# A change to a kernel

A Trainium2 kernel in Tile for eight cores. Each change is traced through the code before it is run; then its result is given, and at the end why.

## The inputs

From the reference program:

~~~python
kernel_name = 'mk_macaron_d1_jaxref_r4_d8c627'
~~~

The reference program's inputs, by name, type and shape, before any split over the cores:

~~~text
L0_attn_resid: bfloat16 [4, 1024, 512]
L0_attn_norm_w: bfloat16 [512]
L0_attn_W_skip: bfloat16 [512, 1024]
L0_attn_W_in: bfloat16 [512, 1024]
L0_attn_conv_w: bfloat16 [4, 1, 1024]
L0_attn_conv_b: bfloat16 [1024]
L0_attn_W_delta_1: bfloat16 [1024, 128]
L0_attn_W_delta_2: bfloat16 [128, 1024]
L0_attn_b_delta_2: bfloat16 [1024]
L0_attn_W_B: bfloat16 [1024, 16]
L0_attn_W_C: bfloat16 [1024, 16]
L0_attn_A_log: bfloat16 [1024, 16]
L0_attn_W_D: bfloat16 [1024]
L0_attn_W_out: bfloat16 [1024, 512]
L0_ffn_W_up: bfloat16 [2048, 512]
L0_ffn_W_gate: bfloat16 [2048, 512]
L0_ffn_W_down: bfloat16 [512, 2048]
~~~

## The kernel

This version passes the check below.

~~~python
import numpy as np
import concourse.bass as bass
from concourse import mybir
bf = mybir.dt.bfloat16
f32 = mybir.dt.float32
A = mybir.AluOpType
AF = mybir.ActivationFunctionType
AX = mybir.AxisListType
RG = [list(range(8))]
mybir_sbuf = bass.MemoryType.SB
AB = ("core_a", "core_b")
ABH = ("core_a", "core_b", "hbm")
CHUNKS = [(0, 256), (256, 256), (512, 256), (768, 256)]
NE = 4
NS = 16
CLAG = 1
LAG = 4
START = 2
TURNS = 2
SLACK = 0.3
QUEUE = 2.0
BIAS = 0.8
HB = 6
NA = 5
AHEAD = 4
def input_shard_spec():
    return {
        "L0_attn_resid": (AB, None, None),
        "L0_attn_W_skip": (None, "hbm"),
        "L0_attn_W_in": (None, "hbm"),
        "L0_attn_conv_w": (None, None, "hbm"),
        "L0_attn_conv_b": ("hbm",),
        "L0_attn_W_delta_1": ("hbm", None),
        "L0_attn_W_delta_2": (None, "hbm"),
        "L0_attn_b_delta_2": ("hbm",),
        "L0_attn_W_B": ("hbm", None),
        "L0_attn_W_C": ("hbm", None),
        "L0_attn_A_log": ("hbm", None),
        "L0_attn_W_D": ("hbm",),
        "L0_attn_W_out": ("hbm", None),
        "L0_ffn_W_up": (ABH, None),
        "L0_ffn_W_gate": (ABH, None),
        "L0_ffn_W_down": (None, ABH),
    }
class Plan:
    def __init__(self):
        self.written, self.read, self.free, self.last = {}, {}, {}, 0.0
        self.slots, self.links = {}, 0.0
    def done_with(self, name, eng=None):
        if name.startswith("dB"):
            return 0.0
        return max([0.0] + [t for d in (self.written, self.read) for e, t in d.get(name, {}).items() if e is not eng])
    def ready(self, name, eng=None):
        return max([0.0] + [t - (0.07 if e is eng else 0.0) for e, t in self.written.get(name, {}).items()])
    def psum(self, pool, tag, bufs):
        def tile(shape, dtype, name, tag=tag):
            t = pool.tile(shape, dtype, name=name, tag=tag)
            used = self.slots.setdefault(tag, [])
            new = t[:].tensor.name
            if len(used) >= bufs:
                used.sort(key=self.done_with)
                self.free[new] = self.done_with(used.pop(0))
            used.append(new)
            return t
        return tile
TABLE = {AF.Exp: 0, AF.Tanh: 0, AF.Softplus: 1}
class Planned:
    def __init__(self, plan, eng, cost):
        self.plan, self.eng, self.cost, self.t, self.table = plan, eng, cost, 0.0, 0
    def __getattr__(self, name):
        f = getattr(self.eng, name)
        def issue(*args, **kw):
            plan = self.plan
            aps = [a for a in (*args, *kw.values()) if isinstance(a, bass.AP)]
            dst = kw["out"] if "out" in kw else args[0]
            srcs = [a for a in aps if a is not dst]
            cols = 1
            for d in dst.shape[1:]:
                cols *= d
            new = dst.tensor.name
            begin = max([self.t, plan.free.get(new, 0.0), plan.done_with(new, self)] + [plan.ready(a.tensor.name, self) for a in srcs])
            end = begin + self.cost(name, cols, dst, srcs)
            if name == "activation" and args[2] in TABLE and TABLE[args[2]] != self.table:
                self.table = TABLE[args[2]]
                end += 1.28
            self.t = end
            plan.written.setdefault(new, {})[self] = end + 0.17
            for a in srcs:
                plan.read.setdefault(a.tensor.name, {})[self] = end + 0.1
            plan.last = max(plan.last, end + 0.17)
            return f(*args, **kw)
        return issue
def vector_cost(name, cols, dst, srcs):
    if name == "tensor_tensor_scan":
        return 0.05 + 0.00208 * cols
    fast = all(a.space == mybir_sbuf and a.dtype == bf for a in (dst, *srcs) if a.shape[-1] > 1)
    if fast and name in ("tensor_tensor", "tensor_copy", "tensor_scalar"):
        return 0.06 + (0.00052 if name == "tensor_tensor" else 0.0004 if name == "tensor_scalar" else 0.00026) * cols
    if name == "tensor_reduce" and cols == 1:
        return 1.13
    if name == "bn_stats":
        return 0.6
    return 0.06 + 0.00105 * cols
def scalar_cost(name, cols, dst, srcs):
    return (0.06 if name == "copy" else 0.18) + 0.00082 * cols
def gpsimd_cost(name, cols, dst, srcs):
    return 0.15 + 0.00195 * cols
def tensor_cost(name, cols, dst, srcs):
    return 0.01 + 0.00044 * cols if name == "matmul" else 0.107
def kernel(tc, ins, outs):
    nc = tc.nc
    plan = Plan()
    V, G = Planned(plan, nc.vector, vector_cost), Planned(plan, nc.gpsimd, gpsimd_cost)
    S, P = Planned(plan, nc.scalar, scalar_cost), Planned(plan, nc.tensor, tensor_cost)
    out = outs[0]
    E = mybir.EngineType
    with (
        tc.sbuf_pool(name="const", bufs=1) as cp,
        tc.sbuf_pool(name="work", bufs=2) as wp,
        tc.sbuf_pool(name="hp", bufs=3) as hp,
        tc.psum_pool(name="ps", bufs=4) as ps,
        tc.psum_pool(name="psb", bufs=3) as psb,
        tc.psum_pool(name="psy", bufs=1) as psy,
        tc.manual_schedule(engines={E.PE, E.Activation, E.DVE, E.Pool}),
    ):
        psw = plan.psum(ps, "w", 4)
        psu = plan.psum(psb, "ub", 3)
        psp = plan.psum(psy, "y", 1)
        def arrival(t):
            plan.last = max(plan.last, plan.ready(t[:].tensor.name))
        def warm(until):
            k = int((until - P.t) / 0.44)
            if k > 0:
                spare = psu([128, 512], f32, name="spare", tag="ub")
                for _ in range(k):
                    P.matmul(spare[:], ident[:], ident[:].unsqueeze(1).broadcast_to([128, 4, 128]), start=True, stop=True)
                P.t = until
        def exchange_time(dst, src):
            cols = 1
            for d in src.shape[1:]:
                cols *= d
            G.t = max(G.t, plan.ready(src.tensor.name)) + 0.1
            plan.links = max(plan.links, G.t + 0.5) + 0.0057 * cols
            plan.written.setdefault(dst.tensor.name, {})["links"] = plan.links + 0.65
        def allgather(dst, src):
            exchange_time(dst, src)
            with tc.collective(replica_groups=RG, shared_outs=[dst], sems=1) as cc:
                inc = cc.remote_dma_broadcast_einops(
                    dst, src, remote_sem=cc.sems[0], repeat="R p f -> S p R f")
                cc.wait_inc(cc.sems[0], inc, acquire=[dst])
        ta = wp.tile([128, 8, 512], bf, name="ta", tag="rv", bufs=2)
        tb = wp.tile([128, 8, 512], bf, name="tb", tag="rv", bufs=2)
        tq1 = wp.tile([128, 2048], bf, name="tq1", tag="dB", bufs=4)
        tq2 = wp.tile([128, 2048], bf, name="tq2", tag="dB", bufs=4)
        wu = ta[:, 0:2, :]
        wg = ta[:, 2:4, :]
        wd = ta[:, 4:6, :].rearrange("p a (b e) -> p (a b) e", e=256)
        junk = ta[:, 6:8, :].rearrange("p a d -> p (a d)")
        nc.sync.dma_start(out=wu, in_=ins["L0_ffn_W_up"].rearrange("(a p) d -> p a d", p=128))
        nc.scalar.dma_start(out=wg, in_=ins["L0_ffn_W_gate"].rearrange("(a p) d -> p a d", p=128))
        nc.sync.dma_start(out=wd, in_=ins["L0_ffn_W_down"].rearrange("(a p) e -> p a e", p=128))
        alog = cp.tile([128, 4, 16], bf, name="alog")
        cbm = cp.tile([128, 512], bf, name="cbm")
        G.memset(cbm[:], 0.0)
        vrow = wp.tile([8, 512], bf, name="vrow", tag="yg", bufs=2)
        def small_loads():
            nc.sync.dma_start(out=vrow[0:4, :], in_=ins["L0_attn_conv_w"].rearrange("k o e -> k (o e)"))
            nc.sync.dma_start(out=vrow[4:5, :], in_=ins["L0_attn_conv_b"][:].unsqueeze(0))
            nc.sync.dma_start(out=vrow[5:6, :], in_=ins["L0_attn_b_delta_2"][:].unsqueeze(0))
            nc.sync.dma_start(out=vrow[6:7, :], in_=ins["L0_attn_W_D"][:].unsqueeze(0))
            nc.sync.dma_start(out=vrow[7:8, :], in_=ins["L0_attn_norm_w"][:].unsqueeze(0))
            nc.sync.dma_start(out=cbm[0:1, :], in_=ins["L0_attn_conv_b"][:].unsqueeze(0))
            nc.sync.dma_start(out=alog[:], in_=ins["L0_attn_A_log"].rearrange("(a p) e -> p a e", p=128))
        par_sp = nc.sync.partition_id() % 2
        xs = []
        resid = ins["L0_attn_resid"]
        for c, (st, L) in enumerate(CHUNKS):
            T = L // 2
            xc = cp.tile([128, 512], bf, name=f"x{c}")
            nc.sync.dma_start(
                out=xc[0:T, :], in_=resid[0, st:st + L, :].rearrange("(j t) d -> j t d", j=2)[bass.ds(par_sp, 1), :, :].rearrange("j t d -> (j t) d"))
            xs.append(xc)
            if c == 1:
                small_loads()
        pb_v = (nc.vector.partition_id() // 2) * 2
        mate_v = pb_v + (nc.vector.partition_id() + 1) % 2
        mine_pe = nc.tensor.partition_id() % 2
        other_pe = (nc.tensor.partition_id() + 1) % 2
        ident = cp.tile([128, 128], bf, name="ident")
        idn = nc.inline_tensor(np.eye(128, dtype=np.float32))
        nc.gpsimd.dma_start(out=ident[:], in_=idn[:])
        ones = cp.tile([128, 128], f32, name="ones")
        G.memset(ones[:], 1.0)
        negh = cp.tile([128, 2], f32, name="negh")
        G.memset(negh[:], -0.5)
        onesb = cp.tile([128, 1], bf, name="onesb")
        bcp = cp.tile([128, 2, 128], bf, name="bcp")
        abuf = [cp.tile([128, 512], f32, name=f"a{i}") for i in range(NA)]
        G.memset(onesb[:], 1.0)
        G.memset(bcp[:], 0.0)
        for at in abuf:
            G.memset(at[:], 0.0)
        for t, at in [(ta, 2.7), (ident, 4.7)] + [(x, 4.4 + 0.4 * i) for i, x in enumerate(xs)]:
            plan.written[t[:].tensor.name] = {"load": at}
        G.t, S.t = 2.0, 4.3
        stats = cp.tile([128, 3], f32, name="stats")
        V.tensor_reduce(out=stats[:, 0:1], in_=wu.rearrange("p a d -> p (a d)"), op=A.add, axis=AX.X, apply_absolute_value=True)
        S.activation(junk, wg.rearrange("p a d -> p (a d)"), AF.Abs, accum_out=stats[:, 1:2])
        V.tensor_reduce(out=stats[:, 2:3], in_=wd.rearrange("p a d -> p (a d)"), op=A.add, axis=AX.X, apply_absolute_value=True)
        stall = cp.tile([128, 8, 3], f32, name="stall")
        allgather(stall[:], stats[:])
        win = cp.tile([128, 4, 512], bf, name="win")
        w1 = cp.tile([128, 4, 128], bf, name="w1")
        wbc = cp.tile([128, 4, 32], bf, name="wbc")
        def early_loads():
            nc.scalar.dma_start(out=win[:], in_=ins["L0_attn_W_in"].rearrange("(a p) e -> p a e", p=128))
            nc.scalar.dma_start(out=w1[:], in_=ins["L0_attn_W_delta_1"].rearrange("(a p) e -> p a e", p=128))
        raws = []
        for iw, (w, na, nb) in enumerate(((wu, 2, 4), (wg, 2, 4), (wd, 4, 2))):
            pt = psw([128, 1024], bf, name="pt", tag="w")
            for b_ in range(nb):
                for a_ in range(na):
                    k_ = b_ * na + a_ if iw == 2 else a_ * nb + b_
                    P.transpose(pt[:, k_ * 128:(k_ + 1) * 128], w[:, a_, b_ * 128:(b_ + 1) * 128], ident[:])
            raw = tb[:, iw * 2:iw * 2 + 2, :].rearrange("p a d -> p (a d)")
            S.copy(raw, pt[:])
            raws.append(raw)
            if iw == 1:
                early_loads()
        tot = cp.tile([128, 3], f32, name="tot")
        scl = cp.tile([128, 3], f32, name="scl")
        thr = cp.tile([128, 3], f32, name="thr")
        nthr = cp.tile([128, 3], f32, name="nthr")
        fs = cp.tile([128, 1], f32, name="fs")
        def scales():
            pst = psw([128, 24], f32, name="pst", tag="w")
            P.matmul(pst[:], ones[:], stall[:].rearrange("p r k -> p (r k)"), start=True, stop=True)
            V.tensor_reduce(out=tot[:], in_=pst[:].rearrange("p (r k) -> p k r", k=3), op=A.add, axis=AX.X)
            V.tensor_scalar(out=scl[:], in0=tot[:], scalar1=1.0 / (2048 * 512), scalar2=1e-8, op0=A.mult, op1=A.add)
            V.tensor_scalar(out=thr[:], in0=scl[:], scalar1=0.5, scalar2=None, op0=A.mult)
            V.tensor_scalar(out=nthr[:], in0=scl[:], scalar1=-0.5, scalar2=None, op0=A.mult)
        def folded_scales():
            V.tensor_scalar(out=fs[:], in0=scl[:, 0:1], scalar1=scl[:, 1:2], scalar2=0.25, op0=A.mult, op1=A.mult)
            V.tensor_scalar(out=fs[:], in0=fs[:], scalar1=scl[:, 2:3], scalar2=None, op0=A.mult)
            V.tensor_scalar(out=sgu[:], in0=scl[:, 0:1], scalar1=0.5, scalar2=None, op0=A.mult)
        sgu = cp.tile([128, 1], f32, name="sgu")
        q1 = tq1[:]
        q2 = tq2[:, 0:1024]
        wq1 = [[cp.tile([128, 8, 512], bf, name=f"wq1{a_}{k}") for k in range(2)] for a_ in range(2)]
        wq2 = [cp.tile([128, 8, 512], bf, name=f"wq2{a_}") for a_ in range(2)]
        def quant(dst, src, tmp, k):
            V.tensor_scalar(out=tmp, in0=src, scalar1=nthr[:, k:k + 1], scalar2=None, op0=A.is_lt)
            V.scalar_tensor_tensor(out=dst, in0=src, scalar=thr[:, k:k + 1], in1=tmp, op0=A.is_gt, op1=A.subtract)
        def quantized_weights(then):
            dsts = [wq1[a_][k] for a_ in range(2) for k in range(2)] + wq2
            with tc.collective(replica_groups=RG, shared_outs=[d[:] for d in dsts], sems=6) as cc:
                incs = []
                for i, d in enumerate(dsts):
                    if i == 2:
                        then()
                    if i < 4:
                        a_, k = i // 2, i % 2
                        src = q1[:, i * 512:(i + 1) * 512]
                        quant(src, raws[k][:, a_ * 512:(a_ + 1) * 512], (junk, tq2[:, 1024:2048])[k][:, a_ * 512:(a_ + 1) * 512], k)
                    else:
                        a_ = i - 4
                        src = q2[:, a_ * 512:(a_ + 1) * 512]
                        quant(src, raws[2][:, a_ * 512:(a_ + 1) * 512], tb[:, 6 + a_, :], 2)
                    exchange_time(d[:], src)
                    incs.append(cc.remote_dma_broadcast_einops(d[:], src, remote_sem=cc.sems[i], repeat="R p f -> S p R f"))
                for sem, inc, d in zip(cc.sems, incs, dsts):
                    cc.wait_inc(sem, inc, acquire=[d[:]])
        vt = cp.tile([128, 4, 8], f32, name="vt")
        wsk = cp.tile([128, 4, 512], bf, name="wsk")
        w2 = cp.tile([128, 512], bf, name="w2")
        wout = cp.tile([128, 4, 512], bf, name="wout")
        A3 = cp.tile([128, 4, 16], f32, name="A3")
        dgw = cp.tile([128, 4, 4, 128], bf, name="dgw")
        dgD = cp.tile([128, 4, 128], bf, name="dgD")
        wD = cp.tile([128, 4], f32, name="wD")
        hst = cp.tile([128, 4, 16], bf, name="hst")
        def columns():
            pv = psw([128, 4, 8], bf, name="pv", tag="w")
            for a_ in range(4):
                P.transpose(pv[:, a_, :], vrow[:, a_ * 128:(a_ + 1) * 128], ident[0:8, 0:8])
            S.copy(vt[:], pv[:])
            S.activation(A3[:], alog[:], AF.Exp)
        def diagonals():
            V.tensor_scalar(out=wD[:], in0=vt[:, :, 6], scalar1=0.5, scalar2=None, op0=A.mult)
            for et in range(NE):
                for k in range(4):
                    V.tensor_scalar(out=dgw[:, et, k, :], in0=ident[:], scalar1=vt[:, et, k:k + 1], scalar2=None, op0=A.mult)
                V.tensor_scalar(out=dgD[:, et, :], in0=ident[:], scalar1=wD[:, et:et + 1], scalar2=None, op0=A.mult)
            V.tensor_scalar(out=A3[:], in0=A3[:], scalar1=-1.0, scalar2=None, op0=A.mult)
        def late_loads():
            nc.scalar.dma_start(out=wbc[:, :, 0:16], in_=ins["L0_attn_W_B"].rearrange("(a p) e -> p a e", p=128))
            nc.scalar.dma_start(out=wbc[:, :, 16:32], in_=ins["L0_attn_W_C"].rearrange("(a p) e -> p a e", p=128))
            nc.scalar.dma_start(out=wsk[:], in_=ins["L0_attn_W_skip"].rearrange("(a p) e -> p a e", p=128))
            nc.scalar.dma_start(out=w2[:], in_=ins["L0_attn_W_delta_2"][:, :])
            nc.scalar.dma_start(out=wout[:], in_=ins["L0_attn_W_out"].rearrange("(a p) e -> p a e", p=128))
        def scale_in():
            for a_ in range(4):
                V.tensor_scalar(out=win[:, a_, :], in0=win[:, a_, :], scalar1=vt[:, a_, 7:8], scalar2=None, op0=A.mult)
            G.tensor_scalar(out=w1[:], in0=w1[:], scalar1=0.5, scalar2=None, op0=A.mult)
            G.tensor_scalar(out=wbc[:, :, 0:16], in0=wbc[:, :, 0:16], scalar1=0.5, scalar2=None, op0=A.mult)
            G.tensor_scalar(out=wbc[:, :, 16:32], in0=wbc[:, :, 16:32], scalar1=0.25, scalar2=None, op0=A.mult)
        def scale_skip():
            for a_ in range(4):
                V.tensor_scalar(out=wsk[:, a_, :], in0=wsk[:, a_, :], scalar1=vt[:, a_, 7:8], scalar2=None, op0=A.mult)
        def stats_of(x, T, both=False):
            bs = wp.tile([128, 6], f32, name="bs", tag="bs")
            V.bn_stats(bs[:T], x)
            mv = wp.tile([128, 8], f32, name="mv", tag="mv")
            V.bn_aggr(mv[:T, 0:2], bs[:T])
            V.tensor_scalar(out=mv[:T, 2:3], in0=mv[:T, 1:2], scalar1=1e-5, scalar2=None, op0=A.add)
            if both:
                V.tensor_scalar(out=mv[:T, 3:4], in0=mv[:T, 1:2], scalar1=1.0 + 1e-5, scalar2=1e-10, op0=A.mult, op1=A.add)
            k = 2 if both else 1
            rs = wp.tile([128, 4], f32, name="rs", tag="rs")
            G.tensor_tensor(out=rs[:T, 0:k], in0=mv[:T, 2:2 + k], in1=negh[:T, 0:k], op=A.pow)
            return mv, rs
        def minus_mean(mv, rs, T):
            G.tensor_scalar(out=rs[:T, 2:3], in0=mv[:T, 0:1], scalar1=rs[:T, 0:1], scalar2=-1.0, op0=A.mult, op1=A.mult)
        def transposed(xn, dst, T):
            pt = psw([128, 4, 128], bf, name="ptx", tag="w")
            for k in range(4):
                P.transpose(pt[:, k, 0:T], xn[:T, k * 128:(k + 1) * 128], ident[0:T, 0:T])
            yield
            S.copy(dst.rearrange("p (k t) -> p k t", k=4), pt[:, :, 0:T])
            yield
        busy = []
        def ffn(x, res, T, spare=False, early=False, quick=False, first=False, halves=1, store=None):
            xn = wp.tile([128, 512], bf, name="xn", tag="xn")
            mv, rs = stats_of(x[:T], T)
            if not quick:
                minus_mean(mv, rs, T)
            yield
            if quick:
                V.tensor_scalar(out=xn[:T], in0=x[:T], scalar1=mv[:T, 0:1], scalar2=rs[:T, 0:1], op0=A.subtract, op1=A.mult)
            else:
                S.activation(xn[:T], x[:T], AF.Identity, scale=rs[:T, 0:1], bias=rs[:T, 2:3])
            yield
            if spare:
                hid = wp.tile([128, 16, 128], bf, name="hid", tag="cr", bufs=2)
            else:
                hid = wp.tile([128, 16, 128], bf, name="hid", tag="hid", bufs=1)
            def needs(t):
                if first:
                    plan.last = 0.01
                arrival(t)
            bank, tag = (psu, "ub") if spare else (psw, "w")
            W, gn = 512, 512 // T
            xT = wp.tile([128, 512], bf, name="xT", tag="xT")
            yield from transposed(xn, xT[:, 0:4 * T], T)
            needs(wq1[0][0])
            while not early and busy:
                yield
            busy.append(1)
            def mm(g, k, pp):
                for i in range(gn):
                    mt = g * gn + i
                    for dk in range(4):
                        P.matmul(pp[:, i * T:(i + 1) * T], wq1[mt // 8][k][:, mt % 8, dk * 128:(dk + 1) * 128], xT[:, dk * T:(dk + 1) * T], start=(dk == 0), stop=(dk == 3))
            relay = not early and not quick
            def relayed(prev):
                gg = wp.tile([128, 512], bf, name="gg", tag="gg", bufs=2)
                S.copy(gg[:, 0:W], prev[2][:, 0:W])
                prev[2] = gg
            def combine(g, th, pu, pg):
                vv = wp.tile([128, 512], bf, name="vv", tag="vv")
                V.scalar_tensor_tensor(out=vv[:, 0:W], in0=th[:, 0:W], scalar=1.0, in1=pu[:, 0:W], op0=A.add, op1=A.mult)
                V.tensor_tensor(out=hid[:, g * gn:(g + 1) * gn, 0:T], in0=vv[:, 0:W].rearrange("p (m t) -> p m t", t=T),
                                in1=pg[:, 0:W].rearrange("p (m t) -> p m t", t=T), op=A.mult)
            prev = None
            for g in range(16 // gn):
                if prev and not relay:
                    combine(g - 1, *prev)
                    if early:
                        yield
                if first and g == 0:
                    warm(plan.ready(wq1[0][0][:].tensor.name))
                pu = bank([128, 512], f32, name="pu", tag=tag)
                mm(g, 0, pu)
                needs(wq1[g * gn // 8][1])
                yield
                if prev and relay:
                    relayed(prev)
                th = wp.tile([128, 512], bf, name="th", tag="th")
                S.activation(th[:, 0:W], pu[:, 0:W], AF.Tanh, scale=sgu[:])
                if prev and relay:
                    combine(g - 1, *prev)
                pg = bank([128, 512], f32, name="pg", tag=tag)
                mm(g, 1, pg)
                needs(wq2[0] if g + 1 == 16 // gn else wq1[(g + 1) * gn // 8][0])
                yield
                prev = [th, pu, pg]
            if relay:
                relayed(prev)
                yield
            combine(16 // gn - 1, *prev)
            pd = bank([128, 512], f32, name="pd", tag=tag)
            for half in range(halves):
                cols = slice(half * 512 // halves, (half + 1) * 512 // halves)
                for mt in range(16):
                    P.matmul(pd[:T, cols], hid[:, mt, 0:T], wq2[mt // 8][:, mt % 8, cols], start=(mt == 0), stop=(mt == 15))
                    if mt % 4 == 3:
                        if mt == 7:
                            needs(wq2[1])
                        yield
                V.scalar_tensor_tensor(out=res[:T, cols], in0=pd[:T, cols], scalar=fs[:T], in1=x[:T, cols], op0=A.mult, op1=A.add)
                if store:
                    store(cols)
                    if half + 1 < halves:
                        pd = bank([128, 512], f32, name="pd", tag=tag)
            busy.pop()
        state = {}
        def stA(c):
            st, L = CHUNKS[c]
            T = L // 2
            cs = state.setdefault(c, {})
            x1 = wp.tile([128, 512], f32, name="x1", tag="x1", bufs=4)
            yield from ffn(xs[c], x1, T, c == 1, c <= 1, c <= 1, c == 0)
            mv, rs = stats_of(x1[:T], T, both=True)
            minus_mean(mv, rs, T)
            G.tensor_scalar(out=rs[:T, 3:4], in0=rs[:T, 0:1], scalar1=1.0, scalar2=None, op0=A.add)
            yield
            xr = wp.tile([128, 512], bf, name="xr", tag="xn")
            V.tensor_scalar(out=xr[:T], in0=x1[:T], scalar1=mv[:T, 0:1], scalar2=rs[:T, 1:2], op0=A.subtract, op1=A.mult)
            yield
            s1 = wp.tile([128, 512], bf, name="s1", tag="s1", bufs=1)
            yield from transposed(xr, s1[:, 0:4 * T], T)
            rv = wp.tile([128, 8, 4 * T], bf, name="rv", tag="rv", bufs=2)
            allgather(rv[:], s1[:, 0:4 * T])
            S.activation(x1[:T], x1[:T], AF.Identity, scale=rs[:T, 3:4], bias=rs[:T, 2:3])
            cs["xy"] = x1
            arrival(rv)
            yield
            xp = wp.tile([128, 4, L + 4], bf, name="xp", tag="xp")
            if c == 0:
                V.memset(xp[:, :, 0:4], 0.0)
            else:
                Lp = CHUNKS[c - 1][1]
                V.tensor_copy(xp[:, :, 0:4], state[c - 1]["xp"][:, :, Lp:Lp + 4])
            cs["xp"] = xp
            V.tensor_copy(
                xp[:, :, 4:L + 4].rearrange("p k (j t) -> p j k t", j=2),
                rv[:, bass.ds(pb_v, 2), :].rearrange("p j (k t) -> p j k t", k=4))
            yield
        def stB(c):
            st, L = CHUNKS[c]
            cs = state[c]
            NJ = L // 128
            xp = cs["xp"]
            xi = wp.tile([128, 4, L], bf, name="xi", tag="xi")
            sk = wp.tile([128, 4, L], bf, name="sk", tag="sk")
            cs["sk"], cs["xi"] = sk, xi
            def silu2(dst, pp, name):
                fl = pp[:].rearrange("p a l -> p (a l)")
                th = wp.tile([128, 2 * L], bf, name=name, tag="th")
                S.activation(th[:], fl, AF.Tanh, scale=0.5)
                yield
                V.scalar_tensor_tensor(out=dst.rearrange("p a l -> p (a l)"), in0=th[:], scalar=1.0, in1=fl, op0=A.add, op1=A.mult)
            def inproj(et):
                px = psw([128, L + 4], f32, name="px", tag="w")
                for dk in range(4):
                    P.matmul(px[:], win[:, dk, et * 128:(et + 1) * 128], xp[:, dk, :], start=(dk == 0), stop=(dk == 3))
                return px
            def conv(et, pc, xe):
                o = pc[:, et % 2, :]
                P.matmul(o, cbm[:, et * 128:(et + 1) * 128], onesb[:].broadcast_to([128, L]), start=True, stop=False)
                for k in range(4):
                    P.matmul(o, dgw[:, et, k, :], xe[:, k + 1:k + 1 + L], start=False, stop=(k == 3))
            px, pend, pc = inproj(0), None, None
            yield
            for et in range(NE):
                xe = wp.tile([128, L + 4], bf, name="xe", tag="xe")
                S.copy(xe[:], px[:])
                if et + 1 < NE:
                    px = inproj(et + 1)
                yield
                if et % 2 == 0:
                    pc = psw([128, 2, L], f32, name="pc", tag="w")
                conv(et, pc, xe)
                if et % 2 == 1:
                    yield
                    yield from silu2(xi[:, et - 1:et + 1, :], pc, "thc")
            yield
            M = L + 32 * NJ
            s2 = wp.tile([128, M], bf, name="s2", tag="s2")
            p1 = psw([128, M], f32, name="p1", tag="w")
            for et in range(NE):
                P.matmul(p1[:, 0:L], w1[:, et, :], xi[:, et, :], start=(et == 0), stop=(et == 3))
            for j in range(NJ):
                for et in range(NE):
                    P.matmul(p1[:, L + j * 32:L + 32 + j * 32], xi[:, et, j * 128:(j + 1) * 128], wbc[:, et, :], start=(et == 0), stop=(et == 3))
            yield
            S.copy(s2[:], p1[:])
            r2v = wp.tile([128, 8, M], bf, name="r2v", tag="r2v", bufs=1)
            allgather(r2v[:], s2[:])
            def skip(h2):
                pk = psw([128, 2, L], f32, name="pk", tag="w")
                for e2 in range(2):
                    et = h2 * 2 + e2
                    for dk in range(4):
                        P.matmul(pk[:, e2, :], wsk[:, dk, et * 128:(et + 1) * 128], xp[:, dk, 4:], start=(dk == 0), stop=(dk == 3))
                yield
                yield from silu2(sk[:, h2 * 2:h2 * 2 + 2, :], pk, "thk")
            if c > 0:
                yield from skip(0)
                yield from skip(1)
            arrival(r2v)
            yield
            d1 = wp.tile([128, L], bf, name="d1", tag="d1")
            V.tensor_tensor(out=d1[:].unsqueeze(1), in0=r2v[:, bass.ds(pb_v, 1), 0:L], in1=r2v[:, bass.ds(pb_v + 1, 1), 0:L], op=A.add)
            V.tensor_tensor(out=bcp[:, 0:NJ, 0:32].unsqueeze(1), in0=r2v[:, bass.ds(pb_v, 1), L:M].rearrange("p r (j n) -> p r j n", j=NJ),
                            in1=r2v[:, bass.ds(pb_v + 1, 1), L:M].rearrange("p r (j n) -> p r j n", j=NJ), op=A.add)
            yield
            pzs = []
            for h2 in range(2):
                pz = psw([128, 2, L], f32, name="pz", tag="w")
                for e2 in range(2):
                    et = h2 * 2 + e2
                    P.matmul(pz[:, e2, :], w2[:, et * 128:(et + 1) * 128], d1[:], start=True, stop=True)
                pzs.append(pz)
            pct = psw([16, L], bf, name="pct", tag="w")
            for j in range(NJ):
                P.transpose(pct[:, j * 128:(j + 1) * 128], bcp[:, j, 16:32], ident[:])
            dB = [wp.tile([128, 16, 128], bf, name="dB", tag="dB", bufs=4) for _ in range(NJ)]
            cs["dB"] = dB
            def diag_b(j, n):
                if c == 0 and n < 8:
                    for m in range(n, n + 4):
                        V.tensor_scalar(out=dB[j][:, m, :], in0=ident[:], scalar1=bcp[:, j, m:m + 1], scalar2=None, op0=A.mult)
                else:
                    G.tensor_tensor(out=dB[j][:, n:n + 4, :], in0=ident[:].unsqueeze(1).broadcast_to([128, 4, 128]),
                                    in1=bcp[:, j, n:n + 4].unsqueeze(2).broadcast_to([128, 4, 128]), op=A.mult)
            ct = wp.tile([16, L], bf, name="ct", tag="ct", bufs=1)
            cr = wp.tile([128, 16, L], bf, name="cr", tag="cr", bufs=2)
            def spread_c():
                cd = nc.dram_tensor(f"c_rows{c}", [16, L], bf)
                nc.sync.dma_start(out=cd[:, :], in_=ct[:])
                nc.sync.dma_start(out=cr[:], in_=cd[:, :].unsqueeze(0).broadcast_to([128, 16, L]))
                cs["cr"] = cr
            if c == 0:
                dl = wp.tile([128, 4, L], bf, name="dl", tag="dl")
                u = wp.tile([128, 4, L], bf, name="u", tag="u", bufs=1)
                uT = wp.tile([128, NJ, 512], bf, name="uT", tag="uT")
                pt = psw([128, NJ, 512], bf, name="ptu", tag="w")
                for et in range(NE):
                    S.activation(dl[:, et, :], pzs[et // 2][:, et % 2, :], AF.Softplus, bias=vt[:, et, 5:6])
                cs["dl"] = dl
                for j in range(NJ):
                    diag_b(j, 0)
                V.tensor_copy(ct[:], pct[:])
                spread_c()
                for n in (8, 12):
                    for j in range(NJ):
                        diag_b(j, n)
                def transposed_u(ets):
                    for et in ets:
                        for j in range(NJ):
                            P.transpose(pt[:, j, et * 128:(et + 1) * 128], u[:, et, j * 128:(j + 1) * 128], ident[:])
                V.tensor_tensor(out=u[:, 0, :], in0=dl[:, 0, :], in1=xi[:, 0, :], op=A.mult)
                transposed_u([0])
                diag_b(0, 4)
                V.tensor_copy(uT[:, :, 0:128], pt[:, :, 0:128])
                V.tensor_tensor(out=u[:, 1:4, :], in0=dl[:, 1:4, :], in1=xi[:, 1:4, :], op=A.mult)
                for j in range(1, NJ):
                    diag_b(j, 4)
                cs["uT"] = uT
                prep(0)
                prep(1)
                transposed_u([1, 2, 3])
                cs["ready"] = True
                yield
                V.tensor_copy(uT[:, :, 128:512], pt[:, :, 128:512])
                yield
                yield from skip(0)
                yield from skip(1)
                return
            dl = wp.tile([128, 4, L], bf, name="dl", tag="dl")
            for et in range(NE):
                S.activation(dl[:, et, :], pzs[et // 2][:, et % 2, :], AF.Softplus, bias=vt[:, et, 5:6])
            cs["dl"] = dl
            S.copy(ct[:], pct[:])
            spread_c()
            diag_b(0, 0)
            if NJ > 1:
                diag_b(1, 0)
            yield
            diag_b(0, 4)
            if NJ > 1:
                diag_b(1, 4)
            yield
            diag_b(0, 8)
            if NJ > 1:
                diag_b(1, 8)
            yield
            u = wp.tile([128, 4, L], bf, name="u", tag="u", bufs=1)
            V.tensor_tensor(out=u[:], in0=dl[:], in1=xi[:], op=A.mult)
            diag_b(0, 12)
            if NJ > 1:
                diag_b(1, 12)
            yield
            uT = wp.tile([128, NJ, 512], bf, name="uT", tag="uT")
            pt = psw([128, NJ, 512], bf, name="ptu", tag="w")
            for j in range(NJ):
                for et in range(NE):
                    P.transpose(pt[:, j, et * 128:(et + 1) * 128], u[:, et, j * 128:(j + 1) * 128], ident[:])
            if c > 0:
                e0 = wp.tile([128, 4, 16], f32, name="e0", tag="e0", bufs=2)
                V.tensor_tensor(out=e0[:], in0=A3[:], in1=dl[:, :, 0:1].broadcast_to([128, 4, 16]), op=A.mult)
                cs["e0"] = e0
            yield
            S.copy(uT[:], pt[:])
            cs["uT"] = uT
            if c > 0:
                S.activation(e0[:], e0[:], AF.Exp)
            cs["ready"] = True
            yield
        NCH = len(CHUNKS)
        items = [(c, et, n0, 512 // L) for c, (st, L) in enumerate(CHUNKS) for et in range(NE) for n0 in range(0, NS, 512 // L)]
        live = {}
        def prep(i):
            c, et, n0, m = items[i]
            L = CHUNKS[c][1]
            cs = state[c]
            if c > 0 and n0 == 0:
                v0 = wp.tile([128, 16], bf, name="v0", tag="v0")
                V.tensor_tensor(out=v0[:], in0=cs["e0"][:, et, :], in1=hst[:, et, :], op=A.mult)
                cs["v0"] = v0
            ub = psu([128, m, L], f32, name="ub", tag="ub")
            NJ = L // 128
            for j in range(NJ):
                P.matmul(ub[:, :, j * 128:(j + 1) * 128], cs["uT"][:, j, et * 128:(et + 1) * 128], cs["dB"][j][:, n0:n0 + m, :],
                         start=True, stop=(j == NJ - 1 > 0 or c == 0))
                if j == 0 and c > 0:
                    P.matmul(ub[:, :, 0:1], ident[:], cs["v0"][:, n0:n0 + m].unsqueeze(2), start=False, stop=True)
            live[i] = ub
        def decay(i):
            c, et, n0, m = items[i]
            L = CHUNKS[c][1]
            at = abuf[i % NA][:].rearrange("p (n l) -> p n l", l=L)
            if et == 0 and n0 < m * NA and c > 0 and CHUNKS[c - 1][1] != L:
                V.memset(at[:, :, 0:1], 0.0)
            for k in range(m):
                S.activation(at[:, k, 1:L], state[c]["dl"][:, et, 1:L], AF.Exp, scale=A3[:, et, n0 + k:n0 + k + 1])
        def accum(i):
            c, et, n0, m = items[i]
            cs = state[c]
            L = CHUNKS[c][1]
            if n0 == 0:
                cs["py"] = psp([128, L], f32, name="py", tag="y")
                P.matmul(cs["py"][:], dgD[:, et, :], cs["xi"][:, et, :], start=True, stop=False)
            hc = live.pop(("hc", i))
            for k in range(m):
                P.matmul(cs["py"][:], ident[:], hc[:, k, :], start=False, stop=(n0 + k == NS - 1))
        def gate(i):
            c, et, n0, m = items[i]
            cs = state[c]
            if n0 + m < NS:
                return
            if et == 0:
                cs["yg"] = wp.tile([128, 4, CHUNKS[c][1]], bf, name="yg", tag="yg", bufs=2)
            V.tensor_tensor(out=cs["yg"][:, et, :], in0=cs["py"][:], in1=cs["sk"][:, et, :], op=A.mult)
            if et == NE - 1:
                cs["gated"] = True
        def scan(i):
            c, et, n0, m = items[i]
            L = CHUNKS[c][1]
            ub = live.pop(i)
            h = hp.tile([128, m, L], bf, name="h", tag="h", bufs=HB)
            V.tensor_tensor_scan(h[:].rearrange("p n l -> p (n l)"), abuf[i % NA][:],
                                 ub[:].rearrange("p n l -> p (n l)"), 0.0, op0=A.mult, op1=A.add)
            live["h", i] = h
        def cmul(i):
            c, et, n0, m = items[i]
            L = CHUNKS[c][1]
            h = live.pop(("h", i))
            if c < NCH - 1:
                S.copy(hst[:, et, n0:n0 + m].unsqueeze(2), h[:, :, L - 1:L])
            hc = hp.tile([128, m, L], bf, name="hc", tag="hc", bufs=7)
            (V if i >= len(items) - 2 else G).tensor_tensor(out=hc[:], in0=h[:], in1=state[c]["cr"][:, n0:n0 + m, :], op=A.mult)
            live["hc", i] = hc
        def post(c):
            st, L = CHUNKS[c]
            cs = state[c]
            while "gated" not in cs:
                yield
            yg = cs["yg"]
            T = L // 2
            po = []
            for half in (other_pe, mine_pe):
                po.append(psw([128, 512], f32, name="po", tag="w"))
                for et in range(NE):
                    P.matmul(po[-1][:T], yg[:, et, bass.ds(half * T, T)], wout[:, et, :], start=(et == 0), stop=(et == 3))
                yield
                if len(po) == 1:
                    s3 = wp.tile([128, 512], bf, name="s3", tag="s3", bufs=1)
                    S.activation(s3[:T], po[0][:T], AF.Copy, scale=0.5)
                    r3 = wp.tile([128, 8, 512], bf, name="r3", tag="rv", bufs=2)
                    allgather(r3[:T], s3[:T])
            x2 = cs["xy"]
            V.scalar_tensor_tensor(out=x2[:T], in0=po[1][:T], scalar=0.5, in1=x2[:T], op0=A.mult, op1=A.add)
            arrival(r3)
            if c == NCH - 1:
                warm(plan.last + 2.5)
            yield
            V.tensor_tensor(out=x2[:T].unsqueeze(1), in0=x2[:T].unsqueeze(1), in1=r3[:T, bass.ds(mate_v, 1), :], op=A.add)
            o = wp.tile([128, 512], bf, name="o", tag="o", bufs=1)
            def store(cols):
                w = cols.stop - cols.start
                r4 = wp.tile([128, 8, w], bf, name="r4", tag="rv", bufs=2)
                allgather(r4[:T], o[:T, cols])
                for b in range(4):
                    (nc.sync, nc.scalar)[b % 2 if c == NCH - 1 else 0].dma_start(
                        out=out[b, st:st + L, cols].rearrange("(j t) d -> t j d", j=2), in_=r4[:T, 2 * b:2 * b + 2, :])
            yield from ffn(x2, o, T, quick=c == NCH - 1, halves=2 if c == NCH - 1 else 1, store=store)
            yield
        done = object()
        def run(*gs):
            gs = list(gs)
            while gs:
                gs = [g for g in gs if next(g, done) is not done]
        def then(*gs):
            for g in gs:
                yield from g
        class Stream:
            def __init__(self, g):
                self.g, self.ready, self.over = g, 0.0, False
            def step(self):
                plan.last = 0.0
                self.over = next(self.g, done) is done
                self.ready = max(self.ready, plan.last)
                return plan.last > 0.0
        a1 = stA(1)
        sideA = then(a1, *[stA(c) for c in range(2, NCH)])
        sideP = then(*[post(c) for c in range(NCH - 1)])
        n = len(items)
        first = {c: next(i for i in range(n) if items[i][0] == c) for c in range(NCH)}
        first[NCH] = n
        def startup():
            a0 = stA(0)
            next(a0)
            next(a0)
            yield
            scales()
            quantized_weights(lambda: (next(a1), next(a1)))
            folded_scales()
            next(a0)
            next(a0)
            yield
            columns()
            diagonals()
            for _ in range(4):
                next(a0)
                yield
            late_loads()
            next(a0)
            yield
            next(a0)
            yield
            scale_in()
            yield from a0
            scale_skip()
            yield
            yield from stB(0)
        B, F, R = Stream(startup()), Stream(sideA), Stream(sideP)
        B.step()
        B.step()
        while "ready" not in state.get(0, {}):
            if "xp" in state[1] or B.ready <= P.t + BIAS or F.ready + BIAS >= B.ready or not F.step():
                B.step()
        for i in range(AHEAD):
            decay(i)
        for i in range(n + LAG + 2):
            if i < n:
                c = items[i][0]
                if i == first[c] + START and c + 1 < NCH:
                    while not B.over:
                        B.step()
                    while "xp" not in state[c + 1]:
                        F.step()
                        R.step()
                    B = Stream(stB(c + 1))
                if i == first[c + 1] - AHEAD and c + 1 < NCH:
                    while "ready" not in state[c + 1]:
                        B.step()
                if i + 2 < n:
                    prep(i + 2)
                if i + AHEAD < n:
                    decay(i + AHEAD)
                scan(i)
            k = i - CLAG
            if 0 <= k < n:
                cmul(k)
            k = i - LAG - 1
            if 0 <= k < n:
                gate(k)
            k = i - LAG
            if 0 <= k < n:
                accum(k)
            for _ in range(TURNS):
                for stream in (B, F, R):
                    if not stream.over and stream.ready <= V.t + SLACK and (stream is B or P.t <= V.t + QUEUE):
                        stream.step()
        run(sideA, sideP, post(NCH - 1))
~~~

## The check

Each version is built for the chip and then run in the instruction-level simulator with its race detector on. The run must end, and the outputs must be finite and agree with the reference within bounds. A version can fail by a data race, a semaphore race, a deadlock, NaN or inf, wrong values, a read of memory that it has not written, or a refusal by the build. The simulator fills memory that was never written with NaN and refuses most reads of bytes that still belong to an earlier tile. Tile gives a tile its slot at its first write; tiles of one tag take their slots in the order in which the code first writes them, while other ready work may be reordered; a deadlock over slots is found when the kernel is built.

## Change 1, to the kernel above

~~~diff
--- before.py
+++ after.py
@@ -46,6 +46,7 @@
     def __init__(self):
         self.written, self.read, self.free, self.last = {}, {}, {}, 0.0
         self.slots, self.links = {}, 0.0
+        self.open, self.owner = {}, None
     def done_with(self, name, eng=None):
         if name.startswith("dB"):
             return 0.0
@@ -53,10 +54,12 @@
     def ready(self, name, eng=None):
         return max([0.0] + [t - (0.07 if e is eng else 0.0) for e, t in self.written.get(name, {}).items()])
     def psum(self, pool, tag, bufs):
-        def tile(shape, dtype, name, tag=tag):
+        def tile(shape, dtype, name, tag=tag, reads=1):
             t = pool.tile(shape, dtype, name=name, tag=tag)
             used = self.slots.setdefault(tag, [])
             new = t[:].tensor.name
+            if tag == "w" and reads:
+                self.open[new] = [self.owner, reads]
             if len(used) >= bufs:
                 used.sort(key=self.done_with)
                 self.free[new] = self.done_with(used.pop(0))
@@ -86,6 +89,10 @@
             self.t = end
             plan.written.setdefault(new, {})[self] = end + 0.17
             for a in srcs:
+                if a.tensor.name in plan.open:
+                    plan.open[a.tensor.name][1] -= 1
+                    if plan.open[a.tensor.name][1] == 0:
+                        del plan.open[a.tensor.name]
                 plan.read.setdefault(a.tensor.name, {})[self] = end + 0.1
             plan.last = max(plan.last, end + 0.17)
             return f(*args, **kw)
@@ -362,42 +369,43 @@
                     for dk in range(4):
                         P.matmul(pp[:, i * T:(i + 1) * T], wq1[mt // 8][k][:, mt % 8, dk * 128:(dk + 1) * 128], xT[:, dk * T:(dk + 1) * T], start=(dk == 0), stop=(dk == 3))
             relay = not early and not quick
-            def relayed(prev):
-                gg = wp.tile([128, 512], bf, name="gg", tag="gg", bufs=2)
-                S.copy(gg[:, 0:W], prev[2][:, 0:W])
-                prev[2] = gg
             def combine(g, th, pu, pg):
                 vv = wp.tile([128, 512], bf, name="vv", tag="vv")
                 V.scalar_tensor_tensor(out=vv[:, 0:W], in0=th[:, 0:W], scalar=1.0, in1=pu[:, 0:W], op0=A.add, op1=A.mult)
-                V.tensor_tensor(out=hid[:, g * gn:(g + 1) * gn, 0:T], in0=vv[:, 0:W].rearrange("p (m t) -> p m t", t=T),
-                                in1=pg[:, 0:W].rearrange("p (m t) -> p m t", t=T), op=A.mult)
+                gg = pg
+                if relay and S.t < V.t + 1.0:
+                    gg = wp.tile([128, 512], bf, name="gg", tag="gg", bufs=2)
+                    S.copy(gg[:, 0:W], pg[:, 0:W])
+                def finish():
+                    V.tensor_tensor(out=hid[:, g * gn:(g + 1) * gn, 0:T], in0=vv[:, 0:W].rearrange("p (m t) -> p m t", t=T),
+                                    in1=gg[:, 0:W].rearrange("p (m t) -> p m t", t=T), op=A.mult)
+                if gg is pg:
+                    finish()
+                    return lambda: None
+                return finish
             prev = None
             for g in range(16 // gn):
-                if prev and not relay:
-                    combine(g - 1, *prev)
+                if prev:
+                    finish = combine(g - 1, *prev)
                     if early:
                         yield
-                if first and g == 0:
-                    warm(plan.ready(wq1[0][0][:].tensor.name))
-                pu = bank([128, 512], f32, name="pu", tag=tag)
+                pu = bank([128, 512], f32, name="pu", tag=tag, reads=2)
                 mm(g, 0, pu)
                 needs(wq1[g * gn // 8][1])
                 yield
-                if prev and relay:
-                    relayed(prev)
+                if prev:
+                    finish()
                 th = wp.tile([128, 512], bf, name="th", tag="th")
                 S.activation(th[:, 0:W], pu[:, 0:W], AF.Tanh, scale=sgu[:])
-                if prev and relay:
-                    combine(g - 1, *prev)
                 pg = bank([128, 512], f32, name="pg", tag=tag)
                 mm(g, 1, pg)
                 needs(wq2[0] if g + 1 == 16 // gn else wq1[(g + 1) * gn // 8][0])
                 yield
                 prev = [th, pu, pg]
+            finish = combine(16 // gn - 1, *prev)
             if relay:
-                relayed(prev)
-                yield
-            combine(16 // gn - 1, *prev)
+                yield
+            finish()
             pd = bank([128, 512], f32, name="pd", tag=tag)
             for half in range(halves):
                 cols = slice(half * 512 // halves, (half + 1) * 512 // halves)
@@ -479,7 +487,7 @@
                     px = inproj(et + 1)
                 yield
                 if et % 2 == 0:
-                    pc = psw([128, 2, L], f32, name="pc", tag="w")
+                    pc = psw([128, 2, L], f32, name="pc", tag="w", reads=2)
                 conv(et, pc, xe)
                 if et % 2 == 1:
                     yield
@@ -498,7 +506,7 @@
             r2v = wp.tile([128, 8, M], bf, name="r2v", tag="r2v", bufs=1)
             allgather(r2v[:], s2[:])
             def skip(h2):
-                pk = psw([128, 2, L], f32, name="pk", tag="w")
+                pk = psw([128, 2, L], f32, name="pk", tag="w", reads=2)
                 for e2 in range(2):
                     et = h2 * 2 + e2
                     for dk in range(4):
@@ -515,16 +523,21 @@
             V.tensor_tensor(out=bcp[:, 0:NJ, 0:32].unsqueeze(1), in0=r2v[:, bass.ds(pb_v, 1), L:M].rearrange("p r (j n) -> p r j n", j=NJ),
                             in1=r2v[:, bass.ds(pb_v + 1, 1), L:M].rearrange("p r (j n) -> p r j n", j=NJ), op=A.add)
             yield
-            pzs = []
+            pct = psw([16, L], bf, name="pct", tag="w")
+            for j in range(NJ):
+                P.transpose(pct[:, j * 128:(j + 1) * 128], bcp[:, j, 16:32], ident[:])
+            ct = wp.tile([16, L], bf, name="ct", tag="ct", bufs=1)
+            V.tensor_copy(ct[:], pct[:]) if c == 0 else S.copy(ct[:], pct[:])
+            dl = wp.tile([128, 4, L], bf, name="dl", tag="dl")
             for h2 in range(2):
-                pz = psw([128, 2, L], f32, name="pz", tag="w")
+                pz = psw([128, 2, L], f32, name="pz", tag="w", reads=2)
                 for e2 in range(2):
                     et = h2 * 2 + e2
                     P.matmul(pz[:, e2, :], w2[:, et * 128:(et + 1) * 128], d1[:], start=True, stop=True)
-                pzs.append(pz)
-            pct = psw([16, L], bf, name="pct", tag="w")
-            for j in range(NJ):
-                P.transpose(pct[:, j * 128:(j + 1) * 128], bcp[:, j, 16:32], ident[:])
+                for e2 in range(2):
+                    et = h2 * 2 + e2
+                    S.activation(dl[:, et, :], pz[:, e2, :], AF.Softplus, bias=vt[:, et, 5:6])
+            cs["dl"] = dl
             dB = [wp.tile([128, 16, 128], bf, name="dB", tag="dB", bufs=4) for _ in range(NJ)]
             cs["dB"] = dB
             def diag_b(j, n):
@@ -534,7 +547,6 @@
                 else:
                     G.tensor_tensor(out=dB[j][:, n:n + 4, :], in0=ident[:].unsqueeze(1).broadcast_to([128, 4, 128]),
                                     in1=bcp[:, j, n:n + 4].unsqueeze(2).broadcast_to([128, 4, 128]), op=A.mult)
-            ct = wp.tile([16, L], bf, name="ct", tag="ct", bufs=1)
             cr = wp.tile([128, 16, L], bf, name="cr", tag="cr", bufs=2)
             def spread_c():
                 cd = nc.dram_tensor(f"c_rows{c}", [16, L], bf)
@@ -542,17 +554,13 @@
                 nc.sync.dma_start(out=cr[:], in_=cd[:, :].unsqueeze(0).broadcast_to([128, 16, L]))
                 cs["cr"] = cr
             if c == 0:
-                dl = wp.tile([128, 4, L], bf, name="dl", tag="dl")
                 u = wp.tile([128, 4, L], bf, name="u", tag="u", bufs=1)
                 uT = wp.tile([128, NJ, 512], bf, name="uT", tag="uT")
-                pt = psw([128, NJ, 512], bf, name="ptu", tag="w")
-                for et in range(NE):
-                    S.activation(dl[:, et, :], pzs[et // 2][:, et % 2, :], AF.Softplus, bias=vt[:, et, 5:6])
-                cs["dl"] = dl
+                pt = psw([128, NJ, 512], bf, name="ptu", tag="w", reads=2)
                 for j in range(NJ):
                     diag_b(j, 0)
-                V.tensor_copy(ct[:], pct[:])
                 spread_c()
+                yield
                 for n in (8, 12):
                     for j in range(NJ):
                         diag_b(j, n)
@@ -562,6 +570,7 @@
                             P.transpose(pt[:, j, et * 128:(et + 1) * 128], u[:, et, j * 128:(j + 1) * 128], ident[:])
                 V.tensor_tensor(out=u[:, 0, :], in0=dl[:, 0, :], in1=xi[:, 0, :], op=A.mult)
                 transposed_u([0])
+                yield
                 diag_b(0, 4)
                 V.tensor_copy(uT[:, :, 0:128], pt[:, :, 0:128])
                 V.tensor_tensor(out=u[:, 1:4, :], in0=dl[:, 1:4, :], in1=xi[:, 1:4, :], op=A.mult)
@@ -578,11 +587,6 @@
                 yield from skip(0)
                 yield from skip(1)
                 return
-            dl = wp.tile([128, 4, L], bf, name="dl", tag="dl")
-            for et in range(NE):
-                S.activation(dl[:, et, :], pzs[et // 2][:, et % 2, :], AF.Softplus, bias=vt[:, et, 5:6])
-            cs["dl"] = dl
-            S.copy(ct[:], pct[:])
             spread_c()
             diag_b(0, 0)
             if NJ > 1:
@@ -680,7 +684,7 @@
             if c < NCH - 1:
                 S.copy(hst[:, et, n0:n0 + m].unsqueeze(2), h[:, :, L - 1:L])
             hc = hp.tile([128, m, L], bf, name="hc", tag="hc", bufs=7)
-            (V if i >= len(items) - 2 else G).tensor_tensor(out=hc[:], in0=h[:], in1=state[c]["cr"][:, n0:n0 + m, :], op=A.mult)
+            (V if i >= len(items) - 2 or G.t > V.t + 2.5 else G).tensor_tensor(out=hc[:], in0=h[:], in1=state[c]["cr"][:, n0:n0 + m, :], op=A.mult)
             live["hc", i] = hc
         def post(c):
             st, L = CHUNKS[c]
@@ -728,8 +732,12 @@
         class Stream:
             def __init__(self, g):
                 self.g, self.ready, self.over = g, 0.0, False
-            def step(self):
-                plan.last = 0.0
+            def held(self):
+                return sum(owner is self for owner, _ in plan.open.values())
+            def step(self, rival=None):
+                if rival and rival.held() and not self.held():
+                    return False
+                plan.last, plan.owner = 0.0, self
                 self.over = next(self.g, done) is done
                 self.ready = max(self.ready, plan.last)
                 return plan.last > 0.0
@@ -780,8 +788,8 @@
                     while not B.over:
                         B.step()
                     while "xp" not in state[c + 1]:
-                        F.step()
-                        R.step()
+                        F.step(R)
+                        R.step(F)
                     B = Stream(stB(c + 1))
                 if i == first[c + 1] - AHEAD and c + 1 < NCH:
                     while "ready" not in state[c + 1]:
@@ -800,8 +808,11 @@
             k = i - LAG
             if 0 <= k < n:
                 accum(k)
+            if n - 8 <= i < n and P.t < V.t:
+                spare = psw([128, 512], f32, name="spare", tag="w", reads=0)
+                P.matmul(spare[:], ident[:], ident[:].unsqueeze(1).broadcast_to([128, 4, 128]), start=True, stop=True)
             for _ in range(TURNS):
                 for stream in (B, F, R):
                     if not stream.over and stream.ready <= V.t + SLACK and (stream is B or P.t <= V.t + QUEUE):
-                        stream.step()
+                        stream.step({F: R, R: F}.get(stream))
         run(sideA, sideP, post(NCH - 1))
~~~

### Trace

1. The hunks, in order.
 - `Plan.__init__` and `psum.tile` gain `open`, `owner` and a `reads` argument, which is build-time bookkeeping for tag "w" (4 banks).
 - `issue` decrements that count for each source AP.
 - `ffn`: `relayed` is folded into `combine`, which may copy pg to `gg` on ScalarE and returns a `finish`. The `warm` call before group 0 is removed.
 - `stB`: pc, pk and ptu get reads=2. pct and ct move ahead of pz, and each pz is consumed by its softplus at once. For c==0 there are two extra yields.
 - `cmul` may choose VectorE when `G.t > V.t + 2.5`.
 - `Stream.step(rival)` refuses under a condition, and the waiting loops pass rivals.
 - The last eight items may issue a spare matmul into tag "w".

2. Are the counts of `open` balanced? A leak would leave `held()` nonzero for ever, and `while "xp" not in state[c + 1]` could then spin.
 - F and R allocate from "w": ptx (one `S.copy`); pu (Tanh, then `scalar_tensor_tensor`, so 2); pg (one `S.copy` into gg, or one V read inside `finish`); pd (one STT); po (one `S.activation`, or one STT).
 - B allocates: px 1; pc 2 (Tanh and STT through `fl`, same tensor name); p1 1; pk 2; pct 1; pz 2 (two softplus); ptu 2 at c==0 (columns 0:128 and 128:512), or 1 at c>0 (`S.copy(uT[:], pt[:])`).
 - Startup pt, pst and pv are read once each.
 - PE writes are dst and not srcs, so they do not decrement.
 Every count reaches 0.

3. Can F and R each refuse for ever? `if rival.held() and not self.held(): return False` blocks F only while R has an open tile, and R then steps freely because its own held is nonzero. The spin points are `while "gated" not in cs: yield` and `while not early and busy: yield`. At the first nothing is allocated yet. At the second ptx has been copied and po[1] has been read by the STT. So a spinning stream holds nothing and the rival is admitted. A stream that holds tiles has `busy` itself or needs no other stream. No livelock remains.

4. Slots of "w": is a fifth tile ever written while four still have readers to be issued? PE, ACT, DVE and Pool keep code order, so that is how a cycle would arise.
 - In ffn, group 0 opens pu0 and pg0 (2 open). `combine(0)` issues the STT on pu0 and either the copy or the product on pg0, before pu1 is allocated. A middle group repeats this. At the last, `finish = combine(...)` closes both before pd. Maximum 2.
 - B holds px plus pc during conv (2), then one at a time: p1, pk, pct, pz, ptu. The old code held two pz, pct and ptu together.
 - F and R exclude each other, so a new tile meets at most 3 others open, within 4 slots.
 Every tile beyond that waits only on readers already issued, so the "w" order is acyclic.

5. The deferred `finish`: does hid reach the down matmuls before it is written? `finish()` follows the next pu matmuls, and the last is called after the optional yield and before `pd = bank(...)`. The closure is built per call, so `g`, `vv` and `gg` are those of its group. vv has 2 slots and gg 2; relay ffns are serialised by `busy`, so one of each is outstanding. th now has its last reader issued before the next group's th: one for ffn plus one for silu2 fits 2 slots. First-trip `prev` is None and `finish` is not called. All of hid's groups precede pd.

6. ScalarE reads pg from PSUM and writes bf16 to SBUF; VectorE then reads vv and gg, both SBUF. In the other branch one operand is PSUM (`pg`) and vv is SBUF. The Trainium skill's PSUM page allows at most one tensor input from PSUM per VectorE instruction, and both branches keep to that.

7. `stB` reordering: `ct` (1 buffer) is now written before pz. Its earlier reader is the previous chunk's DMA, issued a chunk before. bcp is written by V before the transposes that read it, and `spread_c()` still comes after ct's copy. dl is written by softplus before `u` and before any `decay`; tag "dl" has 2 slots, and dl of chunk 2 replaces chunk 0's, whose decays were all issued before stB(2) starts at item first[1]+2.

8. The new yields at c==0: could a consumer pass between? After `spread_c()` diag_b(8, 12) is pending, and after `transposed_u([0])` diag_b(4) and the uT copy. The main loop starts only when `"ready"` is set, after prep(0) and prep(1). Item 8 is the first to read uT columns 128 and up, prepared at i = 6. At i = 2 `while not B.over: B.step()` has already issued `V.tensor_copy(uT[:, :, 128:512], ...)`. The late read closes there.

9. F running in those yields: chunk 1's ffn uses tag "ub" (3 slots), as do prep(0) and prep(1). If pu and pg of that ffn were open at prep(1), prep(1) would wait for a slot. The startup loop prefers F while `B.ready > P.t + BIAS` and `F.ready + BIAS < B.ready`, and stB(0) has waited on the r2v exchange, long enough for F's ffn in the modelled times. The extra yields only add turns for F. Once `"xp" in state[1]`, F is not stepped there. The exact modelled times cannot be formed on paper; some risk stays.

10. Removing `warm` before group 0 drops spare matmuls into a "ub" bank that nothing read. mm(0) still begins no earlier than `plan.ready` of wq1, so P.t is advanced anyway. No data wait goes with it, since the weights are awaited by `cc.wait_inc(..., acquire=...)`.

11. `cmul` on V: h, cr and hc are bf16 SBUF tiles starting at partition 0, so both inputs share a quadrant. hc has 7 slots, read by accum 3 trips later. scan(i) precedes cmul(i-1) on V, and h(i-1) was written by V earlier, with Tile tracking the read. No later instruction is needed by it.

12. Spare matmul at i in n-8..n-1 (n = 128, so 120 to 127): [128,512] f32 is 2 KiB, one bank; ident is initialised; reads=0 adds no holder. At that time B has reached `ready` for chunk 3 and F is past its last xp, so only R holds up to 2 slots. A slot is available, and with no reader the tile frees after its write.

13. Final `run`: it uses bare `next`, without the rival rule. sideP may hold pu and pg (2), and post(3) holds one po before waiting on `busy`. That is 3 of 4.

14. Weighing: arithmetic is unchanged, names are defined, and PSUM stays at 4+3+1 = 8 banks. The riskiest new access is the deferred read of gg by `finish`, closed by `finish()` before `pd = bank(...)`. The residual hazard is a slot cycle on "ub" at startup, from shifted stream timing. The forecast is that it passes.

Verdict before the run: it passes the check (chance of passing: 84 in 100).

### Result

The version passed the check.

## Why change 1 passed

A near version deadlocked:

~~~text
concourse.bass_interp.DeadlockException: Deadlock detected!
Tile pu_1856 (needed by I-1857, InstMatmult from kernel.py::91) is waiting for a slot of tag 'w' of pool 'ps' (bufs=4); all of that tag's slots are held by pc_1843, pg_1790, pu_1751, px_1851.
If the tiles on a line above must be live at the same time, raise bufs= for their tag or give some of them another tag.
Core 0, ins I-1858, InstMatmult from kernel.py::91 deadlocked waiting for instruction I-1857, InstMatmult from kernel.py::91 to start in instruction I-1858
Core 0, ins I-1859, InstMatmult from kernel.py::91 deadlocked waiting for instruction I-1858, InstMatmult from kernel.py::91 to start in instruction I-1859
[cut]
~~~

From that version to this one (the hunks that bear on the fault; 9 others are left out):

~~~diff
--- before.py
+++ after.py
@@ -363,33 +370,32 @@
                         P.matmul(pp[:, i * T:(i + 1) * T], wq1[mt // 8][k][:, mt % 8, dk * 128:(dk + 1) * 128], xT[:, dk * T:(dk + 1) * T], start=(dk == 0), stop=(dk == 3))
             relay = not early and not quick
-            def relayed(prev):
-                if S.t > V.t + 1.0:
-                    return
-                gg = wp.tile([128, 512], bf, name="gg", tag="gg", bufs=2)
-                S.copy(gg[:, 0:W], prev[2][:, 0:W])
-                prev[2] = gg
             def combine(g, th, pu, pg):
                 vv = wp.tile([128, 512], bf, name="vv", tag="vv")
                 V.scalar_tensor_tensor(out=vv[:, 0:W], in0=th[:, 0:W], scalar=1.0, in1=pu[:, 0:W], op0=A.add, op1=A.mult)
-                V.tensor_tensor(out=hid[:, g * gn:(g + 1) * gn, 0:T], in0=vv[:, 0:W].rearrange("p (m t) -> p m t", t=T),
-                                in1=pg[:, 0:W].rearrange("p (m t) -> p m t", t=T), op=A.mult)
+                gg = pg
+                if relay and S.t < V.t + 1.0:
+                    gg = wp.tile([128, 512], bf, name="gg", tag="gg", bufs=2)
+                    S.copy(gg[:, 0:W], pg[:, 0:W])
+                def finish():
+                    V.tensor_tensor(out=hid[:, g * gn:(g + 1) * gn, 0:T], in0=vv[:, 0:W].rearrange("p (m t) -> p m t", t=T),
+                                    in1=gg[:, 0:W].rearrange("p (m t) -> p m t", t=T), op=A.mult)
+                if gg is pg:
+                    finish()
+                    return lambda: None
+                return finish
             prev = None
             for g in range(16 // gn):
-                if prev and not relay:
-                    combine(g - 1, *prev)
+                if prev:
+                    finish = combine(g - 1, *prev)
                     if early:
                         yield
-                if first and g == 0:
-                    warm(plan.ready(wq1[0][0][:].tensor.name))
-                pu = bank([128, 512], f32, name="pu", tag=tag)
+                pu = bank([128, 512], f32, name="pu", tag=tag, reads=2)
                 mm(g, 0, pu)
                 needs(wq1[g * gn // 8][1])
                 yield
-                if prev and relay:
-                    relayed(prev)
+                if prev:
+                    finish()
                 th = wp.tile([128, 512], bf, name="th", tag="th")
                 S.activation(th[:, 0:W], pu[:, 0:W], AF.Tanh, scale=sgu[:])
-                if prev and relay:
-                    combine(g - 1, *prev)
                 pg = bank([128, 512], f32, name="pg", tag=tag)
                 mm(g, 1, pg)
@@ -518,21 +524,23 @@
                             in1=r2v[:, bass.ds(pb_v + 1, 1), L:M].rearrange("p r (j n) -> p r j n", j=NJ), op=A.add)
             yield
-            pzs = []
+            pct = psw([16, L], bf, name="pct", tag="w")
+            for j in range(NJ):
+                P.transpose(pct[:, j * 128:(j + 1) * 128], bcp[:, j, 16:32], ident[:])
+            ct = wp.tile([16, L], bf, name="ct", tag="ct", bufs=1)
+            V.tensor_copy(ct[:], pct[:]) if c == 0 else S.copy(ct[:], pct[:])
+            dl = wp.tile([128, 4, L], bf, name="dl", tag="dl")
             for h2 in range(2):
-                pz = psw([128, 2, L], f32, name="pz", tag="w")
+                pz = psw([128, 2, L], f32, name="pz", tag="w", reads=2)
                 for e2 in range(2):
                     et = h2 * 2 + e2
                     P.matmul(pz[:, e2, :], w2[:, et * 128:(et + 1) * 128], d1[:], start=True, stop=True)
-                pzs.append(pz)
-            pct = psw([16, L], bf, name="pct", tag="w")
-            for j in range(NJ):
-                P.transpose(pct[:, j * 128:(j + 1) * 128], bcp[:, j, 16:32], ident[:])
+                for e2 in range(2):
+                    et = h2 * 2 + e2
+                    S.activation(dl[:, et, :], pz[:, e2, :], AF.Softplus, bias=vt[:, et, 5:6])
+            cs["dl"] = dl
             dB = [wp.tile([128, 16, 128], bf, name="dB", tag="dB", bufs=4) for _ in range(NJ)]
             cs["dB"] = dB
             def diag_b(j, n):
-                if c > 0 and G.t > V.t + 1.5 and S.t < V.t + 1.0:
-                    for m in range(n, n + 4):
-                        S.activation(dB[j][:, m, :], ident[:], AF.Copy, scale=bcp[:, j, m:m + 1])
-                elif c == 0 and n < 8:
+                if c == 0 and n < 8:
                     for m in range(n, n + 4):
                         V.tensor_scalar(out=dB[j][:, m, :], in0=ident[:], scalar1=bcp[:, j, m:m + 1], scalar2=None, op0=A.mult)
@@ -736,6 +733,10 @@
             def __init__(self, g):
                 self.g, self.ready, self.over = g, 0.0, False
-            def step(self):
-                plan.last = 0.0
+            def held(self):
+                return sum(owner is self for owner, _ in plan.open.values())
+            def step(self, rival=None):
+                if rival and rival.held() and not self.held():
+                    return False
+                plan.last, plan.owner = 0.0, self
                 self.over = next(self.g, done) is done
                 self.ready = max(self.ready, plan.last)
@@ -788,6 +789,6 @@
                         B.step()
                     while "xp" not in state[c + 1]:
-                        F.step()
-                        R.step()
+                        F.step(R)
+                        R.step(F)
                     B = Stream(stB(c + 1))
                 if i == first[c + 1] - AHEAD and c + 1 < NCH:
@@ -809,9 +810,9 @@
                 accum(k)
             if n - 8 <= i < n and P.t < V.t:
-                spare = psw([128, 512], f32, name="spare", tag="w")
+                spare = psw([128, 512], f32, name="spare", tag="w", reads=0)
                 P.matmul(spare[:], ident[:], ident[:].unsqueeze(1).broadcast_to([128, 4, 128]), start=True, stop=True)
             for _ in range(TURNS):
                 for stream in (B, F, R):
                     if not stream.over and stream.ready <= V.t + SLACK and (stream is B or P.t <= V.t + QUEUE):
-                        stream.step()
+                        stream.step({F: R, R: F}.get(stream))
         run(sideA, sideP, post(NCH - 1))
~~~

The riskiest place is tag "w": 4 banks shared by B, F and R, with engines kept in code order. In the near version a relay `ffn` took the next `pu` before its `if prev and relay: combine(g - 1, *prev)`. One `ffn` therefore held `pu`, `pg` and the new `pu`: 3. Its message shows exactly that beside B's conv pair: `pu_1856` waits while `pc_1843, pg_1790, pu_1751, px_1851` hold all 4.

The message does not name what stopped the holders' readers. Likely they stood, on VectorE or ScalarE, behind work needing matmuls queued on TensorE after `pu_1856`.

Here `finish = combine(g - 1, *prev)` stands before `pu = bank(...)`. The `scalar_tensor_tensor` on the old `pu`, and either the copy or the product reading the old `pg`, are issued first. An `ffn` then has at most 2 banks with a reader still to be issued. B has at most 2: `px` and `pc`, while `pct` and each `pz` are now consumed at once instead of standing together. `if rival.held() and not self.held(): return False` keeps F and R from adding up, so 2 + 2 = 4 fits.

The deciding rule, from the code and the message: when a tile is taken while at most 3 others of its tag still have readers to be issued, it waits only on readers already issued.

On a chip. No chip run of this version is shown, and a pass in the simulator leaves that open.

The trace in hindsight. The forecast was right. Step 4 decided it: `combine` before the next `pu`, B at 2, F and R exclusive, hence no fifth open tile. Steps 2 and 3 support it by showing that the counts reach 0 and that refusals cannot spin for ever.

Two side remarks in it are false, and neither touches the verdict. Step 14 says that arithmetic is unchanged, but the kernel before copied every relay `pg` to the bf16 tile `gg`, and `combine` now does so only if `S.t < V.t + 1.0`, so the rounding can differ; the result stayed within the check's bounds. Step 4 says that the old code held two pz, pct and ptu together, but `ptu` was first written after the readers of both pz and of pct had been issued, so only three had readers still to be issued at once.

The recount agrees: 4 chunks × 4 × 8 = 128 items, the spare at 120 to 127, `prep(8)` at i = 6, banks 4 + 3 + 1 = 8.

Step 9 rested on modelled times not worked out on paper: `prep(0)` and `prep(1)` plus an open `pu` and `pg` would want 4 of the 3 "ub" slots. The pass shows that no cycle closed there in this build, but no printed line forbids it.

To carry over. When generators interleave on engines kept in code order and share one PSUM tag, count per stream the tiles whose last reader is not yet issued at each allocation and yield. If the largest allowed sum, the new tile included, fits the tag's slots, a new tile waits only on readers already issued.
